# Conditioned channel mixing, windowed block-cache attention, adapter projection, residual

A Trainium2 kernel in raw Bass, and a series of changes to it. Each change is traced through the code, then its result is given.

Five engine programs run the same slot schedule through `run_slots`: slots -8 to 7 unrolled, a hardware loop over sixteen slots at a time, and an unrolled tail to `LAST`. The tensor engine makes scores in `ps_u`, turns the exponentials in `ps_t`, multiplies by the values into `ps_o`, and runs the small steps (qT, keys, x2, x3, xa, x4) through the two banks of `ps_m`. The scalar engine does the exponentials and most PSUM copies, the vector engine the maxima, reciprocals, rotations and key copies, and the Pool and sync queues move gathered blocks, spills and outputs. Counting semaphores order everything: `place` numbers each small step within its bank, `s_full` and `s_empty` count fills and copies, and most other counts are a slot's own plus a multiple of `it`.

## The inputs

The reference program's inputs, by name, type and shape:

~~~text
x: float32 [128, 32, 256]
itok_B_1_198: int32 [128]
itok_Bx257_0_4111: int32 [128, 257]
itok_B_37_3939: int32 [128]
itok_B_0_7: int32 [128]
itok_B_0_6: int32 [128]
L0_cond_weights: float32 [200, 32, 32]
L1_cond_Wq: float32 [256, 256]
L1_cond_Wk: float32 [128, 256]
L1_cond_Wv: float32 [128, 256]
L1_cond_Wo: float32 [256, 256]
L1_cond_q_norm_scale: float32 [32]
L1_cond_k_norm_scale: float32 [32]
L1_cond_k_blocks: float32 [4112, 4, 16, 32]
L1_cond_v_blocks: float32 [4112, 4, 16, 32]
L2_cond_weights: float32 [8, 32, 32]
L3_cond_W: float32 [256, 256]
L3_cond_A: float32 [8, 16, 256]
L3_cond_Bm: float32 [8, 256, 16]
L3_cond_scalings: float32 [8]
~~~

## The kernel

This version passes the check below. Parts that the changes do not touch are left out, as marked.

~~~python
import math
from contextlib import ExitStack
import concourse.bass as bass
from concourse import mybir
def cond_resid_kernel(
    nc, x, cond, table, kvlen, subj, adapt, w0, wq, wk, wv, wo, qscale, kscale, k_blocks, v_blocks, w2, w3, a3, b3, s3, out
):
    f32, bf16, i32 = mybir.dt.float32, mybir.dt.bfloat16, mybir.dt.int32
    ALU = mybir.AluOpType
    ACT = mybir.ActivationFunctionType
    AX = mybir.AxisListType
    B, C, T = x.shape
    NBLK = table.shape[1]
    POOL_BLOCKS, G, BLOCK, HD = k_blocks.shape
    H = wq.shape[0] // HD
    HPG = H // G
    KVD = G * HD
    WINDOW = 128
    W = 11
    WP = 12
    KEYS = W * BLOCK
    GB = 8
    ROWS = GB * W
    NG = B // GB
    TB = 128 // C
    NT = B // TB
    NS = (C + BLOCK - 2) // BLOCK + 1
    NW = NS * B
    HB = BLOCK // 2
    HK = HB * W
    NA, RANK = a3.shape[0], a3.shape[1]
    SCALE = 256.0 ** -0.5
    EPS = 1e-6
    SKIP = 16384.0
    DROP = 1048576.0
    NEG = -1e30
    HALF = HD // 2
# ... lines 38 to 41 left out
    q_d = nc.dram_tensor("q_spill", [NT, 128, T], f32, kind="Internal").ap()
    v_d = nc.dram_tensor("values_by_group", [NG, BLOCK, ROWS, KVD], f32, kind="Internal").ap()
    x1_d = nc.dram_tensor("x1_spill", [NT, 128, T], f32, kind="Internal").ap()
    w0_d = nc.dram_tensor("w0_picked", [B, C * C], f32, kind="Internal").ap()
    w2_d = nc.dram_tensor("w2_picked", [B, C * C], f32, kind="Internal").ap()
    new_d = nc.dram_tensor("written_blocks", [NW * BLOCK, 2 * KVD], f32, kind="Internal").ap()
# ... lines 48 to 50 left out
    with ctx:
        def sb(name, shape, dt=f32):
            return ctx.enter_context(nc.sbuf_tensor(name, shape, dt))
        def sem(name):
            return ctx.enter_context(nc.semaphore(name))
# ... lines 56 to 84 left out
        SPILLS = 12
# ... lines 86 to 171 left out
        def kv_tile(n):
            return old_by_tile[:, n - 8, :] if 8 <= n < 24 else kv[:, n % 8, :]
# ... lines 174 to 181 left out
        QUERIES = list(range(8, 24)) + list(range(2)) + list(range(24, NT)) + list(range(2, 8))
        spilled = [n for n in QUERIES if n >= 4]
        def q1_tile(n):
            if n < 4:
                return q1s[n] if n < 2 else qs[n - 2]
            u = spilled.index(n) % SPILLS
            return q1s[2 + u] if u < 4 else xin[u - 4][:, :] if u < 8 else x1s[u - 8]
        ps_u = [ctx.enter_context(nc.psum_tensor(f"score_banks{i}", [128, 2, 512], f32)) for i in range(2)]
        ps = [ps_u[i // 2][:, i % 2, :] for i in range(4)] + [
            ctx.enter_context(nc.psum_tensor(f"bank{i}", [128, 512], f32)) for i in range(4, 8)]
        ps_t, ps_o, ps_m = ps[4], ps[5], [ps[6], ps[7]]
        NORM_AT = TB * HPG * C
# ... lines 194 to 235 left out
        def load_bd(queue, part):
            tiles = slice(part * NT // 4, part * NT // 4 + NT // 4)
            by_tile = w0_d.rearrange("(n f) (c d) -> f c n d", f=TB, d=C)
            for f in range(TB):
                queue.dma_start(bd[C * f:C * f + C, tiles, C * f:C * f + C], by_tile[f, :, tiles, :]).then_inc(s_bd0[part], 16)
        block = ctx.enter_context(nc.Block())
        mark = {}
        cmark_iota, cmark_ones, cmark_masks = 5, 6, 9
        cmark_all = cmark_masks + 4 + HALF
        PREP = {0: [("k0", None)], 1: [("k1", None)], 3: [("qT", 0)], 4: [("k2", None)], 5: [("k3", None)], 7: [("qT", 1)]}
        FIRST_PREP = {0: [("qT", 0)], 1: [("qT", 1)], 2: [("k0", None)], 3: [("k1", None)], 4: [("k2", None)],
                      5: [("k3", None)]}
        FIN = {3: ("x2", 7), 0: ("x3", 8), 1: ("xa", 9), 2: ("x4", 10)}
        LAST = 4 * (NT - 1) + 11
        BANK = {"x4": 0, "qT": 0, "x3": 1, "x2": 1, "xa": 1, "k0": 0, "k1": 0, "k2": 0, "k3": 0}
        def fin_step(k):
            kind, lag = FIN[k % 4]
            n = (k - lag) // 4
            return [(kind, n)] if 0 <= n < NT else []
        def prep_steps(k):
            grp, table = k // 8 + 1, PREP if k >= 0 else FIRST_PREP
            if not 0 <= grp < NG:
                return []
            return [(kind, grp if u is None else 2 * grp + u) for kind, u in table.get(k % 8, [])]
        def rope_slots(n):
            first = 8 * (n // 2 - 1)
            if n == 2:
                return first, first + 1, first + 2
            return (first + 2, first + 3, first + 4) if n % 2 else (first - 2, first, first + 1)
        def rope_tiles(k, stage):
            return [n for n in range(2, NT) if rope_slots(n)[stage] == k]
        FIRST_KEYS = [(f"k{i}", 0) for i in range(4)]
        place = {}
        served = [0, 0]
        for k in range(-8, LAST + 1):
# ... lines 271 to 274 left out
        PER_LOOP = [16, 12]
        LOOPS = B // 16 - 2
        EARLY = 4
        ROPE = 6
        def rope_of_tile(tile):
            return tile - 2
        def misc(step, it):
            bank, before = place[step]
            return bank, before + PER_LOOP[bank] * it
        def await_bank(eng, step, it):
            bank, before = misc(step, it)
            if not isinstance(before, int) or before > 0:
                eng.wait_ge(s_empty[bank], before)
        def await_step(eng, step, it):
            bank, before = misc(step, it)
            eng.wait_ge(s_full[bank], before + 1)
        def await_copied(eng, step, it):
            bank, before = misc(step, it)
            eng.wait_ge(s_empty[bank], before + 1)
        def await_keys(eng, grp, it):
            last = {place[(f"k{i}", grp)][0]: (f"k{i}", grp) for i in range(4)}
            for step in last.values():
                await_copied(eng, step, it)
        def reordered_piece(i, which, piece):
            at = slice(4 * piece, 4 * piece + 4)
            return (new[i][0:ROWS, at, which, :].rearrange("p o (g d) -> p g o d", g=G),
                    old[i][0:ROWS, which, :].rearrange("p (g o d) -> p g o d", g=G, o=BLOCK)[:, :, at, :])
        def pieces_in_slot(k, by_slot):
            if k in (2, 3):
                return 0, (2 * (k - 2), 2 * (k - 2) + 1)
            kk = k + EARLY
            if k < 4 or kk // 8 + 2 >= NG:
                return 0, ()
            return kk // 8 % 2, by_slot.get(k % 8, ())
        def await_refill(eng, k, it, values):
            kk = max(k, 0) + EARLY
            i, fills = kk // 8 % 2, it + kk // 16 + 1
            eng.wait_ge(s_gold[i], 32 * fills + 32)
            if values:
                eng.wait_ge(s_vst[i], 16 * fills)
            else:
                await_keys(eng, kk // 8, it)
        def run_slots(eng, slot):
            for k in range(-8, 8):
                slot(0, k)
            with eng.Fori(0, LOOPS) as it:
                for k in range(8, 24):
                    slot(it, k)
            for k in range(8 + 16 * LOOPS, LAST + 1):
                slot(0, k)
        @block.vector
        def _(dve):
            v = nc.vector
            done = [0]
            def put(ins):
                done[0] += 1
                ins.then_inc(s_dset, 1)
            def settled():
                dve.wait_ge(s_dset, done[0])
# ... lines 334 to 411 left out
            BIG = 12582912.0
            TWO_PI = 2.0 * math.pi
# ... lines 414 to 416 left out
            PI = 3.1415925
# ... lines 418 to 499 left out
                def shaped(ap):
                    return ap.rearrange("p (a h d) -> p a h d", a=outer, d=HD)
                def cut(ap, lo, hi):
                    return ap[:, :, :, lo:hi]
                def over_heads(ap, lo, hi):
                    one = ap[:, :, lo:hi].unsqueeze(2) if ap.shape[1] == outer else ap[:, :, lo:hi].unsqueeze(1)
                    return one.broadcast_to([128, outer, inner, hi - lo])
# ... lines 507 to 525 left out
            def first_pieces(i):
                dve.wait_ge(s_gold[i], 32)
                dve.wait_ge(s_qp, 1 + QUERIES.index((23, NT - 1)[i]))
                for piece in range(4):
                    v.tensor_copy(*reordered_piece(i, 0, piece)).then_inc(s_order[i], 1)
            def look_up_block(w):
                v.scalar_tensor_tensor(pick[:, :], iota[:, 0:NBLK], slots[:, NS + w:NS + w + 1], tab[:, :], ALU.is_equal, ALU.mult,
                                       accum_out=blk[:, NS + w:NS + w + 1]).then_inc(s_look, 1)
# ... lines 534 to 537 left out
            def keys_of(p):
                tiles = old_by_tile[:, 2 * p - 8:2 * p - 6, :] if 4 <= p < 12 else kv[:, 2 * p % 8:2 * p % 8 + 2, :]
                return tiles[:, :, 0:KVD].rearrange("p a (h d) -> p a h d", d=HD)
            def source_of(i):
                return keys_of(i) if i < NT // 2 else q1s[i - NT // 2].rearrange("p (g h d) -> p g h d", g=G, d=HD)
            def rope_tables(i):
                which, tiles = (1, slice(2 * i, 2 * i + 2)) if i < NT // 2 else (0, slice(i - NT // 2, i - NT // 2 + 1))
                return ctab[:, which, tiles, :], stab[:, which, tiles, :]
# ... lines 546 to 550 left out
            def kwait(upto):
                dve.wait_ge(s_krope, upto)
# ... lines 553 to 556 left out
                    def shaped(ap):
                        return ap.rearrange("p (a h d) -> p a h d", a=outer, d=HD)
                    def over_heads(ap, lo, hi):
                        one = ap[:, :, lo:hi].unsqueeze(2) if ap.shape[1] == outer else ap[:, :, lo:hi].unsqueeze(1)
                        return one.broadcast_to([128, outer, inner, hi - lo])
# ... lines 562 to 613 left out
            def scale_queries(it, n):
                scale_by_rstd(qr[n % 2][:, :].rearrange("p (h g d) -> p g h d", g=G, d=HD), s_qrd, rope_of_tile(4 * it + n), n % 2)
# ... lines 616 to 654 left out
            def band(half):
                tiles = slice(NT // 2 * half, NT // 2 * half + NT // 2)
                dve.wait_ge(s_pen1, NT // 2 * half + NT // 2)
                v.tensor_scalar(pens[:, tiles, :], pens[:, tiles, :], (WINDOW / 2.0) ** 2, None, ALU.is_gt).then_inc(s_pen, 1)
# ... lines 659 to 668 left out
            first_pieces(1)
            def copy_keys(it, k):
                for kind, n in prep_steps(k):
                    bank, _ = misc((kind, n), it)
                    if kind in ("k0", "k1", "k2", "k3"):
                        await_step(dve, (kind, n), it)
                        o = 4 * int(kind[1])
                        v.tensor_copy(kT[n % 2][:, :, o:o + 4, :].rearrange("p f o w -> p o f w"),
                                      ps_m[bank][:, 0:4 * ROWS].rearrange("p (o w f) -> p o f w", o=4, w=W)).then_inc(s_empty[bank], 1)
            def slot(it, k):
                b = 16 * it + k
                if k % 2 == 0 and 0 <= k < B:
                    dve.wait_ge(s_qk, 8 * it + k // 2 + 1)
                    for half in range(2):
                        v.tensor_reduce(nmax[:, k // 2 % 2, 2 * half:2 * half + 2], ps_u[half][:, :, 0:KEYS], AX.X, ALU.max,
                                        negate=True).then_inc(s_max, 1)
                if k % 2 == 0 and 0 <= k // 2 - 1 < B // 2:
                    j = k // 2 - 1
# ... lines 687 to 689 left out
                    if j >= 2:
                        dve.wait_ge(s_nt, 8 * it + j - 1)
                    v.tensor_copy(rrep[:, j % 2, :].rearrange("p (g d) -> p g d", g=G),
                                  rrec[:, j % 2, :].unsqueeze(2).broadcast_to([128, G, HD])).then_inc(s_rrep, 1)
                if k % 4 == 2 and 0 <= (k - 6) // 4 < NT:
                    n = (k - 6) // 4
                    dve.wait_ge(s_ntc, 4 * it + n + 1)
                    dve.wait_ge(s_pv, 8 * it + 2 * n + 2)
                    v.tensor_tensor(oT[n % 2][:, :, :, :].rearrange("p h f t -> p f h t"),
                                    ps_o[:, 0:NORM_AT].rearrange("p (f h t) -> p f h t", f=TB, h=HPG),
                                    norm[n % 2][:, :].rearrange("p (f h t) -> p f h t", f=TB, h=HPG), ALU.mult).then_inc(s_oc, 1)
                for kind, n in fin_step(k):
                    bank, _ = misc((kind, n), it)
                    if kind == "x3":
                        await_step(dve, (kind, n), it)
                        v.tensor_copy(x3T[n % 2][:, :, :].rearrange("p c t -> p (c t)"), ps_m[bank][:, 0:T]).then_inc(s_empty[bank], 1)
                if k % 2 == 0 and k >= 0:
                    copy_keys(it, k)
                for n in rope_tiles(k, 2):
                    scale_queries(it, n)
                for n in rope_tiles(k, 1):
                    rotate_queries(it, n, (1,))
                for n in rope_tiles(k, 0):
                    if k < 4:
                        dve.wait_ge(s_qc, QUERIES.index(n) + 1)
                    else:
                        dve.wait_ge(s_q[n % 2], 16 * (2 * it + n // 2) - 16)
                    rotate_queries(it, n, (0,))
                if k < 0:
                    copy_keys(it, k)
                if k == 1:
                    band(1)
                i, pieces = pieces_in_slot(k, {6: (0, 1), 7: (2, 3)})
                for piece in pieces:
                    if piece == 0:
                        await_refill(dve, k, it, False)
                    v.tensor_copy(*reordered_piece(i, 0, piece)).then_inc(s_order[i], 1)
                for kind, n in fin_step(k):
                    bank, _ = misc((kind, n), it)
                    if kind == "x2":
                        dve.wait_ge(s_x1[n % 4], 16 * (it + n // 4) + 16)
                        await_step(dve, (kind, n), it)
                        v.tensor_tensor(x2s[n % 2][:, :], ps_m[bank][:, 0:T], xin[n % 4][:, :], ALU.add).then_inc(s_empty[bank], 1)
                    if kind == "xa":
                        await_step(dve, (kind, n), it)
                        v.tensor_tensor(xam[n % 2][:, :].rearrange("p (f t) -> p f t", f=TB),
                                        ps_m[bank][:, 0:128].rearrange("p (f t) -> p f t", f=TB),
                                        amask[:, bass.ds(16 * it + 4 * n, TB)].unsqueeze(2).broadcast_to([128, TB, C]),
                                        ALU.mult).then_inc(s_empty[bank], 1)
                if k % 2 == 1 and k > 0:
                    copy_keys(it, k)
            run_slots(dve, slot)
        @block.gpsimd
        def _(pool):
            made = [0]
            def make(ins):
                made[0] += 1
                ins.then_inc(s_cchain, 1)
            def settled():
                pool.wait_ge(s_cchain, made[0])
# ... lines 750 to 757 left out
            def pick_weights(i, s_idx, idx, w):
                pool.wait_ge(s_idx, 16)
                pool.indirect_dma_start(out=wpick[i][:, :], out_offset=None, in_=w.rearrange("s c d -> s (c d)"),
                                        in_offset=bass.IndirectOffsetOnAxis(ap=idx[:, 0:1], axis=0),
                                        bounds_check=w.shape[0] - 1, oob_is_err=False).then_inc(s_pick[i], 16)
            pick_weights(0, s_cond, cond_i, w0)
            make(pool.memset(ones[:, :], 1.0))
# ... lines 765 to 783 left out
            for i in range(2):
                if i == 1:
                    pick_weights(1, s_subj, subj_i, w2)
                    pool.wait_ge(s_pickw[0], 16)
                for j, src in enumerate((k_old, v_old)):
                    pool.indirect_dma_start(out=old[i][:, j, :], out_offset=None, in_=src,
                                            in_offset=bass.IndirectOffsetOnAxis(ap=base_idx[:, i:i + 1], axis=0),
                                            bounds_check=POOL_BLOCKS - 1, oob_is_err=False).then_inc(s_bg[2 * i + j], 16)
            pool.wait_ge(s_bdz, 1)
            for part in (2, 3):
                load_bd(pool, part)
            pool.wait_ge(s_w3, 32)
            for r in range(2):
                at = wnat[:, 12 + 3 * r, :]
                pool.tensor_tensor(out=at, in0=at, in1=ident[:, :], op=ALU.add).then_inc(s_w3i, 1)
            def past_waits():
                pool.sem_inc(s_passed, 1)
            def rstd(index, i):
                pool.wait_ge(s_ms, index + 1)
                pool.tensor_tensor(out=rms[:, i, 2, :], in0=rms[:, i, 1, :], in1=halfpow[:, :], op=ALU.pow).then_inc(s_rstd, 1)
            def scatter_pair(p):
                pool.wait_ge(s_kr, p + 1)
                past_waits()
                for n in (2 * p, 2 * p + 1):
                    landed = s_scat[n] if n < 8 else s_scat_mid if n < 24 else s_scat_end
                    pool.indirect_dma_start(out=new_d, out_offset=bass.IndirectOffsetOnAxis(ap=tok_idx[:, n:n + 1], axis=0),
                                            in_=kv_tile(n), in_offset=None,
                                            bounds_check=NW * BLOCK - 1, oob_is_err=False).then_inc(landed, 16)
            def fetch_old(i, idx):
                for j, src in enumerate((k_old, v_old)):
# ... lines 814 to 820 left out
            def stage_index(i, j, g2):
                past_waits()
                pool.tensor_copy(g_idx[0:ROWS, 2 * i + j:2 * i + j + 1], rd_idx[0:ROWS, j, bass.ds(g2, 1)]).then_inc(s_gix[j], 1)
# ... lines 824 to 854 left out
            for i in range(2):
                pool.wait_ge(s_order[i], 8)
                past_waits()
                fetch_new(i, rd_idx[0:ROWS, 1, i:i + 1])
                if i == 0:
                    fetch_old(0, rd_idx[0:ROWS, 0, 2:3])
            def slot(it, k):
                b = 16 * it + k
                for n in rope_tiles(k, 0):
                    rstd(rope_of_tile(4 * it + n), n % 2)
                if k == 0:
                    pool.wait_ge(s_vst[0], 16)
                    past_waits()
                    fetch_old(1, rd_idx[0:ROWS, 0, 3:4])
                if k == 4:
                    pool.wait_ge(s_gnew[0], 16)
                    gather_new(0, 2, 16)
                kk = k + EARLY
                i, j, grp = (kk // 8) % 2, kk % 8, kk // 8 + 2
                if j == 4 and k > 0 and grp < NG:
                    fills = it + kk // 16 + 1
                    pool.wait_ge(s_gnew[i], 16 * fills)
                    gather_new(i, 2 * it + grp, 8 * fills + 8)
                if k % 8 == 5 and k >= 0 and k // 8 + 4 < NG:
                    gather_old(k // 8 % 2, 2 * it + k // 8 + 4)
            run_slots(pool, slot)
        @block.sync
        def _(sp):
            column = "(b u) -> b u"
            sp.dma_start(kvlen_i[:, :], kvlen.rearrange(column, u=1)).then_inc(s_len, 16)
            sp.dma_start(cond_i[:, :], cond.rearrange(column, u=1)).then_inc(s_cond, 16)
            sp.dma_start(table_i[:, :], table).then_inc(s_tab, 16)
            sp.dma_start(subj_i[:, :], subj.rearrange(column, u=1)).then_inc(s_subj, 16)
            for u in range(4):
                sp.dma_start(xin[u][:, :], x_t[u, :, :]).then_inc(s_xin[u], 16)
            sp.wait_ge(s_dset, mark["w0"])
            sp.dma_start(w0_d, wpick[0][:, :]).then_inc(s_pickw[0], 16)
            sp.wait_ge(s_bdz, 1)
            sp.wait_ge(s_pickw[0], 16)
            load_bd(sp, 0)
            def past_waits():
                sp.sem_inc(s_sp_passed, 1)
            for n in range(NT):
# ... lines 898 to 907 left out
                if n == 12:
                    sp.wait_ge(s_dset, mark["w1"])
                    sp.dma_start(w2_d, wpick[1][:, :]).then_inc(s_pickw[1], 16)
            def store_values(i, g):
                sp.dma_start(v_d[g, :, :, :].rearrange("o r d -> r o d"), new[i][0:ROWS, :, 1, :]).then_inc(s_vst[i], 16)
# ... lines 913 to 916 left out
            for u in range(2):
                sp.sem_inc(s_out[u], 16)
            for i, n in enumerate(QUERIES):
                if n >= 4:
                    sp.wait_ge(s_qc, i + 1)
                    sp.dma_start(q_d[n, :, :], q1_tile(n)).then_inc(s_qsp[spilled.index(n) % SPILLS], 16)
            for i in range(2):
                sp.wait_ge(s_gnew[i], 16)
                store_values(i, i)
            sp.wait_ge(s_vst[0], 16)
            load_values(0, 0)
            for u in range(SPILLS):
                sp.wait_ge(s_qsp[u], 16 * len(spilled[u::SPILLS]))
            for u in range(4):
                sp.wait_ge(s_spill[u], 16 * (NT // 4))
            for u in range(4):
                sp.dma_start(xin[u][:, :], x1_d[u, :, :]).then_inc(s_x1[u], 16)
            def slot(it, k):
                grp = k // 8 + 1
                for n in rope_tiles(k, 2):
                    if n + 2 < NT:
                        sp.wait_ge(s_rope, ROPE * rope_of_tile(4 * it + n) + ROPE)
                        past_waits()
                        sp.dma_start(qs[n % 2][:, :], q_d[4 * it + n + 2, :, :]).then_inc(s_q[n % 2], 16)
                if k in (5, 11) or k > 11 and k % 8 == 3 and grp < NG:
                    sp.wait_ge(s_vst[grp % 2], 16 * (it + grp // 2) + 16)
                    if grp >= 2:
                        past_waits()
                        sp.wait_ge(s_pv, 8 * it + GB // 2 * (grp - 1))
                    past_waits()
                    load_values(grp % 2, 2 * it + grp)
                for kind, n in fin_step(k):
                    if kind == "x2" and n + 4 < NT:
                        await_copied(sp, (kind, n), it)
                        sp.dma_start(xin[n % 4][:, :], x1_d[4 * it + n + 4, :, :]).then_inc(s_x1[n % 4], 16)
                    if kind == "x4":
                        await_copied(sp, (kind, n), it)
                        sp.dma_start(out_t[4 * it + n, :, :], x4s[n % 2][:, :]).then_inc(s_out[n % 2], 16)
                if k % 8 == 5 and k > 0 and k // 8 + 2 < NG:
                    grp = k // 8 + 2
                    sp.wait_ge(s_gnew[grp % 2], 16 * (it + grp // 2) + 16)
                    past_waits()
                    store_values(grp % 2, 2 * it + grp)
# ... lines 960 to 963 left out
        def _(act):
            a = nc.scalar
            halves = "o (c d) -> o c d"
            act.wait_ge(s_cchain, 1)
            a.activation(bd[:, :, :].rearrange("p n d -> p (n d)"), zcol[:, :].broadcast_to([128, NT * 128]), ACT.Copy).then_inc(s_bdz, 1)
            act.dma_start(wnat[:, 0:2, :], wk.rearrange(halves, c=2)).then_inc(s_wk, 16)
            act.dma_start(wnat[:, 2:4, :], wv.rearrange(halves, c=2)).then_inc(s_wk, 16)
# ... lines 971 to 974 left out
            for at, w, s_w in ((4, wq, s_wq), (8, wo, s_wo), (12, w3, s_w3)):
                for r in range(2):
                    rows = w[128 * r:128 * r + 128, :]
                    act.dma_start(wnat[:, at + 2 * r:at + 2 * r + 2, :], rows.rearrange(halves, c=2)).then_inc(s_w, 16)
            act.dma_start(wnat[:, 16:18, :], a3.rearrange("a r (c d) -> (a r) c d", c=2)).then_inc(s_ab, 16)
            def copy_weights(i, dst, src):
                act.wait_ge(s_wt, i + 1)
                a.activation(dst[:, :, :].rearrange("p c o -> p (c o)"), src[:, :], ACT.Copy).then_inc(s_wtc, 1)
            for i, dst in enumerate((wkvT, wqT)):
                copy_weights(i, dst, ps[i])
            act.wait_ge(s_bdz, 1)
            act.wait_ge(s_pickw[0], 16)
            load_bd(act, 1)
            act.wait_ge(s_dset, mark["angles"])
# ... lines 989 to 993 left out
            act.wait_ge(s_trig, 3)
            a.activation(trig[:, 0, :, :], trig[:, 0, :, :], ACT.Copy, scale=-2.0, bias=1.0).then_inc(s_trig, 1)
            def permute_base(i, j):
                act.wait_ge(s_bg[2 * i + j], 16)
                a.activation(new[i][:, :, j, :].rearrange("p o (g d) -> p g o d", g=G),
                             old[i][:, j, :].rearrange("p (g o d) -> p g o d", g=G, o=BLOCK), ACT.Copy).then_inc(s_perm, 1)
                if j == 1:
                    act.wait_ge(s_perm, 2)
                    act.dma_start(new_rows[0], new[i][:, :, :, :].rearrange("p o k c -> p (o k c)")).then_inc(s_bs[i], 16)
            def copy_x1T(n):
                act.wait_ge(s_l0, n + 1)
                if n in (8, 24):
                    act.wait_ge(s_bs[n // 16], 16)
                a.activation(x1T_tile(n).rearrange("p c t -> p (c t)"), ps[n % 2][:, 0:T], ACT.Copy).then_inc(s_xtc, 1)
            def copy_kv_x1(n):
                act.wait_ge(s_kvp, n + 1)
                if n == 8:
                    act.wait_ge(s_permd, 2)
                if n >= 24:
                    act.wait_ge(s_scat[n - 24], 16)
                a.activation(kv_tile(n), ps[4 + n % 2][:, 0:2 * KVD], ACT.Copy).then_inc(s_kvc, 1)
                if n >= 4:
                    act.wait_ge(s_spill[n % 4], 16 * (n // 4))
                a.activation(x1s[n % 4][:, :], ps[2 + n % 2][:, 0:T], ACT.Copy).then_inc(s_x1c, 1)
            def squares(i, src):
                if i > 0:
# ... lines 1020 to 1026 left out
            def root(i):
                act.wait_ge(s_kms, i + 1)
                a.activation(kn[:, i % 2, 2, :], kn[:, i % 2, 1, :], ACT.Sqrt).then_inc(s_sqrt, 1)
            def regroup_wo():
                act.wait_ge(s_wo, 32)
                act.wait_ge(s_wt, 1)
                for r in range(2):
                    a.activation(wnat[:, 2 * r:2 * r + 2, :].rearrange("p h (g d) -> p h g d", g=G),
                                 wnat[:, 8 + 2 * r:10 + 2 * r, :].rearrange("p b c -> p (b c)").rearrange("p (g h d) -> p h g d", g=G, h=HPG),
                                 ACT.Copy).then_inc(s_woh, 1)
            LATE_WEIGHTS = {8: (2, woT, ps[7]), 10: (3, w3T, ps[6]), 12: (4, abT, ps[7])}
            a.activation(qr[1][:, :], zcol[:, :].broadcast_to([128, T]), ACT.Copy).then_inc(s_zero, 1)
            act.wait_ge(s_zero, 1)
            act.dma_start(new_rows[1].rearrange("b (o c) -> b o c", c=T), qr[1][:, :].unsqueeze(1).broadcast_to([128, BLOCK, T])).then_inc(s_zfill, 16)
# ... lines 1041 to 1054 left out
                    copy_weights(*LATE_WEIGHTS[n])
            root(NT // 2 - 1)
            def first_pieces(i):
                act.wait_ge(s_gold[i], 32)
                for piece in range(4):
                    a.activation(*reordered_piece(i, 1, piece), ACT.Copy).then_inc(s_order[i], 1)
            by_tile = w2_d.rearrange("(n f) (c d) -> f c n d", f=TB, d=C)
            for i, n in enumerate(QUERIES):
                act.wait_ge(s_qp, i + 1)
                if n >= 4 and spilled.index(n) >= SPILLS:
                    act.wait_ge(s_qsp[spilled.index(n) % SPILLS], 16 * (spilled.index(n) // SPILLS))
                if n >= 4 and 8 <= spilled.index(n) < SPILLS:
                    act.wait_ge(s_spill[spilled.index(n) - 8], 16 * (NT // 4))
                a.activation(q1_tile(n), ps[i % 2][:, 0:T], ACT.Copy).then_inc(s_qc, 1)
                if i == 0:
                    act.wait_ge(s_dset, mark["second"])
# ... lines 1071 to 1073 left out
                if n < 2:
                    act.wait_ge(s_qc, i + 1)
                    squares(NT // 2 + n, q1s[n].rearrange("p (g h d) -> p g h d", g=G, d=HD))
                if n == 24:
                    root(NT // 2 + 1)
                    a.activation(exp_of_zero[:, :], zcol[:, :], ACT.Exp)
                if n == 11:
                    act.wait_ge(s_pickw[1], 16)
                    for f in range(TB):
                        act.dma_start(bd[C * f:C * f + C, :, C * f:C * f + C], by_tile[f]).then_inc(s_bd2, 16)
                if n == 0:
                    first_pieces(0)
                if n == NT - 1:
                    first_pieces(1)
            V_PIECES = {4: (0,), 5: (1,), 6: (2,), 7: (3,)}
            def exponentials(it, k, half):
                if 0 <= k < B:
                    if half == 0 and k >= 4:
                        act.wait_ge(s_rec, 8 * it + k // 2 - 1)
                        act.wait_ge(s_pt, 16 * it + k - 2)
                    act.wait_ge(s_max, 16 * it + k + half + 1)
                    for i in range(2):
                        g = 2 * half + i
                        last = a.activation(pex[:, k // 2 % 2, g, :], ps_u[half][:, i, 0:KEYS], ACT.Exp,
                                            bias=nmax[:, k // 2 % 2, g:g + 1], accum_out=rsum[:, k // 2 % 2, g:g + 1])
                    last.then_inc(s_exp, 1)
            def copy_turned(it, k, half):
                if 0 <= k // 2 - 1 < B // 2:
                    if half == 0 and k >= 4:
                        act.wait_ge(s_pv, 8 * it + k // 2 - 1)
                    act.wait_ge(s_pt, 16 * it + k - 1 + half)
                    a.activation(pT[:, 2 * half:2 * half + 2, :, :].rearrange("p g c r -> p (g c r)"), ps_t[0:HK, :],
                                 ACT.Copy).then_inc(s_ptc, 1)
            def slot(it, k):
                b = 16 * it + k
                if k % 4 == 2 and 0 <= (k - 6) // 4 < NT:
                    n = (k - 6) // 4
                    act.wait_ge(s_nt, 8 * it + 2 * n + 2)
                    if n >= 2:
                        act.wait_ge(s_oc, 4 * it + n - 1)
                    a.activation(norm[n % 2][:, :], ps_o[:, NORM_AT:2 * NORM_AT], ACT.Copy).then_inc(s_ntc, 1)
                i, pieces = pieces_in_slot(k, V_PIECES)
                if k % 2 == 0:
                    exponentials(it, k, 0)
                    copy_turned(it, k, 0)
                    exponentials(it, k, 1)
                for kind, n in fin_step(k - 1):
                    bank, _ = misc((kind, n), it)
                    if kind == "x4":
                        if k >= 11:
                            act.wait_ge(s_out[n % 2], 16 * (2 * it + n // 2) + 16)
                        await_step(act, (kind, n), it)
                        a.activation(x4s[n % 2][:, :], ps_m[bank][:, 0:T], ACT.Copy).then_inc(s_empty[bank], 1)
                if k % 2 == 1:
                    copy_turned(it, k - 1, 1)
                for piece in pieces:
                    if piece == 0:
                        await_refill(act, k, it, True)
                    a.activation(*reordered_piece(i, 1, piece), ACT.Copy).then_inc(s_order[i], 1)
                for kind, n in prep_steps(k):
                    bank, _ = misc((kind, n), it)
                    m = ps_m[bank]
                    if kind == "qT":
                        await_step(act, (kind, n), it)
                        a.activation(qT[n // 2 % 2][:, TB * (n % 2):TB * (n % 2) + TB, :, :],
                                     m[:, 0:HPG * 128].rearrange("p (h f t) -> p f h t", h=HPG, f=TB),
                                     ACT.Copy, scale=SCALE).then_inc(s_empty[bank], 1)
            run_slots(act, slot)
        @block.tensor
        def _(pe):
            mm, turn_over = nc.tensor.matmul, nc.tensor.transpose
            def turn_weights(i, bank):
                o = bank[:, :].rearrange("p (c o) -> p c o", c=2)
                for c in range(2):
# ... lines 1148 to 1159 left out
            def row_in_every_partition(s_done):
                mm(ps[6][:, 0:NW], ones[:, :], diag[:, :, :].rearrange("p s b -> p (s b)"), start=True, stop=True).then_inc(s_done, 1)
            def relay(rows, bank):
                for at, i in enumerate(rows):
# ... lines 1164 to 1184 left out
            def first_stage(n):
                if n % 8 == 0:
                    pe.wait_ge(s_bd0[n // 8], 16 * TB)
                pe.wait_ge(s_xin[n % 4], 16 * (n // 4) + 16)
                if n >= 2:
# ... lines 1190 to 1207 left out
            for n in range(NT):
# ... lines 1209 to 1225 left out
                if n == 29:
                    pe.wait_ge(s_wtc, 5)
                    pe.wait_ge(s_dset, mark["reads"])
                    for j in range(2):
                        mm(ps[7][0:ROWS, NG * j:NG * j + NG], gspread[:, j, :, :].rearrange("p w f -> p (w f)"), of_group[:, :],
                           start=True, stop=True)
                    mm(ps[7][:, 128:128 + B], ones[:, :], adiag[:, :], start=True, stop=True).then_inc(s_reads, 1)
            for i, n in enumerate(QUERIES):
                if i >= 2:
# ... lines 1235 to 1244 left out
            pe.wait_ge(s_pen, 1)
            def misc_step(it, kind, n):
                bank, _ = misc((kind, n), it)
                m = ps_m[bank]
                if kind == "qT":
                    pe.wait_ge(s_qrd, 4 * it + n + 1)
                    await_bank(pe, (kind, n), it)
                    for h in range(HPG):
                        last = turn_over(m[:, 128 * h:128 * h + 128],
                                         qr[n % 2][:, 128 * h:128 * h + 128], ident[:, :])
                if kind[0] == "k":
                    i, o0 = n % 2, 4 * int(kind[1])
                    if kind == "k0":
                        pe.wait_ge(s_gnew[i], 16 * (it + n // 2) + 16)
                    await_bank(pe, (kind, n), it)
                    for o in range(4):
                        last = turn_over(m[:, ROWS * o:ROWS * o + ROWS], new[i][0:ROWS, o0 + o, 0, :], ident[0:ROWS, 0:ROWS])
                if kind == "x2":
                    pe.wait_ge(s_oc, 4 * it + n + 1)
                    await_bank(pe, (kind, n), it)
                    for h in range(HPG):
                        last = mm(m[:, 0:T], oT[n % 2][:, h, :, :].rearrange("p f t -> p (f t)"), woT[:, h, :],
                                  start=(h == 0), stop=(h == HPG - 1))
                if kind == "x3":
                    if n == 0:
                        pe.wait_ge(s_bd2, 16 * TB)
                    await_copied(pe, ("x2", n), it)
                    await_bank(pe, (kind, n), it)
                    for c in range(2):
                        last = mm(m[:, 128 * c:128 * c + 128], x2s[n % 2][:, 128 * c:128 * c + 128],
                                  bd[:, bass.ds(4 * it + n, 1), :].rearrange("p a b -> p (a b)"), start=True, stop=True)
                if kind == "xa":
                    await_copied(pe, ("x3", n), it)
                    await_bank(pe, (kind, n), it)
                    for c in range(2):
                        last = mm(m[:, 0:128], abT[:, 0, 128 * c:128 * c + 128], x3T[n % 2][:, c, :], start=(c == 0), stop=(c == 1))
                if kind == "x4":
                    await_copied(pe, ("xa", n), it)
                    await_bank(pe, (kind, n), it)
                    for c in range(2):
                        mm(m[:, 0:T], x3T[n % 2][:, c, :], w3T[:, c, :], start=(c == 0), stop=False)
                    last = mm(m[:, 0:T], xam[n % 2][:, :], abT[:, 1, :], start=False, stop=True)
                last.then_inc(s_full[bank], 1)
            def turn_half(it, k, half):
                pe.wait_ge(s_exp, 16 * it + k - 1 + half)
                if k >= 4 or half == 1:
                    pe.wait_ge(s_ptc, 16 * it + k - 2 + half)
                for i in range(2):
                    for c in range(2):
                        at = 128 * (2 * i + c)
                        last = turn_over(ps_t[0:HK, at:at + 128], pex[:, (k // 2 - 1) % 2, 2 * half + i, HK * c:HK * c + HK], ident[:, :])
                last.then_inc(s_pt, 1)
            def penalties(it, k, half):
                if k >= 2:
                    pe.wait_ge(s_exp, 16 * it + k - 1 + half)
                for i in range(2):
                    mm(ps_u[half][:, i, 0:KEYS], mask_sel[:, k // 2 % 2, :],
                       pens[:, bass.ds(4 * it + k // 4, 1), :].rearrange("p a k -> p (a k)"), start=True, stop=False)
            def slot(it, k):
                b = 16 * it + k
                if k % 2 == 0 and 0 <= k < B:
                    grp, f, n = k // 8, k % 8, k // 4
                    if k == 4:
                        pe.wait_ge(s_pen, 2)
                    if k % 4 == 0:
                        await_copied(pe, ("qT", n), it)
                    if f == 0:
                        await_keys(pe, grp, it)
                    if k == 0:
                        penalties(it, k, 0)
                    penalties(it, k, 1)
                    for f2 in range(2):
                        for g in range(G):
                            rows = slice(HD * g, HD * g + HD)
                            last = mm(ps_u[g // 2][HPG * C * f2:HPG * C * f2 + HPG * C, g % 2, 0:KEYS],
                                      qT[grp % 2][rows, f + f2, :, :].rearrange("p h t -> p (h t)"),
                                      kT[grp % 2][rows, f + f2, :, :].rearrange("p o w -> p (o w)"), start=False, stop=True)
                    last.then_inc(s_qk, 1)
                if k % 2 == 0 and 0 <= k - 4 < B:
                    kb = k - 4
                    pe.wait_ge(s_ptc, b - 2)
                    if kb % GB == 0:
                        pe.wait_ge(s_vin[kb // GB % 2], 32 * (it + kb // 16) + 32)
                    if kb % 4 == 0 and kb >= 4:
                        pe.wait_ge(s_oc, 4 * it + kb // 4)
                    if kb % 4 == 2:
                        pe.wait_ge(s_ntc, 4 * it + kb // 4 + 1)
                    for f2 in range(2):
                        f = kb % GB + f2
                        col = HPG * C * (f % TB)
                        for c in range(2):
                            for g in range(G):
                                last = mm(ps_o[HD * g:HD * g + HD, col:col + HPG * C], vg[kb // GB % 2][:, c, f, HD * g:HD * g + HD],
                                          pT[:, g, c, HPG * C * f2:HPG * C * f2 + HPG * C], start=(c == 0), stop=(c == 1))
                    last.then_inc(s_pv, 1)
                if k % 2 == 1 and 0 < k < B - 1:
                    penalties(it, k + 1, 0)
                if 0 <= k // 2 - 1 < B // 2:
                    turn_half(it, k - k % 2, k % 2)
                for kind, n in fin_step(k) + prep_steps(k):
                    misc_step(it, kind, n)
                if k % 2 == 1 and 0 <= k // 2 - 1 < B // 2:
                    j = k // 2 - 1
                    pe.wait_ge(s_rrep, 8 * it + j + 1)
                    at = NORM_AT + 128 * (j % 2)
                    turn_over(ps_o[:, at:at + 128], rrep[:, j % 2, :], ident[:, :]).then_inc(s_nt, 1)
            run_slots(pe, slot)
_INS = ["x", "itok_B_1_198", "itok_Bx257_0_4111", "itok_B_37_3939", "itok_B_0_7", "itok_B_0_6", "L0_cond_weights", "L1_cond_Wq",
        "L1_cond_Wk", "L1_cond_Wv", "L1_cond_Wo", "L1_cond_q_norm_scale", "L1_cond_k_norm_scale", "L1_cond_k_blocks",
        "L1_cond_v_blocks", "L2_cond_weights", "L3_cond_W", "L3_cond_A", "L3_cond_Bm", "L3_cond_scalings"]
_OUTS = [((128, 32, 256), "float32")]
def kernel(**inputs):
# ... lines 1357 to 1362 left out
    for name in _INS:
        a = _np.ascontiguousarray(inputs[name])
        arrays[f"in_{name}_dram"] = a
        args.append(nc.dram_tensor(f"in_{name}_dram", a.shape, _mybir.dt.from_np(a.dtype), kind="ExternalInput").ap())
    for i, (shape, dtype) in enumerate(_OUTS):
        dt = _mybir.dt.from_np(_np.dtype(dtype))
        args.append(nc.dram_tensor(f"out_{i}_dram", shape, dt, kind="ExternalOutput").ap())
# ... lines 1370 to 1373 left out
~~~

## The check

Each version is built for the chip and then run in the instruction-level simulator with its race detector on. The run must end, and the outputs must be finite and agree with the reference within bounds. A version can fail by a data race (a PSUM bank conflict among them), a semaphore race, a deadlock, NaN or inf, wrong values, a read of memory that it has not written, or a refusal by the build. The simulator fills memory that was never written with NaN and refuses most reads of bytes that still belong to an earlier tile.

## Change 1, to the kernel above

~~~diff
--- before.py
+++ after.py
@@ -1106,12 +1106,6 @@
                                  ACT.Copy).then_inc(s_ptc, 1)
             def slot(it, k):
                 b = 16 * it + k
-                if k % 4 == 2 and 0 <= (k - 6) // 4 < NT:
-                    n = (k - 6) // 4
-                    act.wait_ge(s_nt, 8 * it + 2 * n + 2)
-                    if n >= 2:
-                        act.wait_ge(s_oc, 4 * it + n - 1)
-                    a.activation(norm[n % 2][:, :], ps_o[:, NORM_AT:2 * NORM_AT], ACT.Copy).then_inc(s_ntc, 1)
                 i, pieces = pieces_in_slot(k, V_PIECES)
                 if k % 2 == 0:
                     exponentials(it, k, 0)
@@ -1126,6 +1120,12 @@
                         a.activation(x4s[n % 2][:, :], ps_m[bank][:, 0:T], ACT.Copy).then_inc(s_empty[bank], 1)
                 if k % 2 == 1:
                     copy_turned(it, k - 1, 1)
+                if k % 4 == 1 and 0 <= (k - 5) // 4 < NT:
+                    n = (k - 5) // 4
+                    act.wait_ge(s_nt, 8 * it + 2 * n + 2)
+                    if n >= 2:
+                        act.wait_ge(s_oc, 4 * it + n - 1)
+                    a.activation(norm[n % 2][:, :], ps_o[:, NORM_AT:2 * NORM_AT], ACT.Copy).then_inc(s_ntc, 1)
                 for piece in pieces:
                     if piece == 0:
                         await_refill(act, k, it, True)
@@ -1300,6 +1300,12 @@
                 for i in range(2):
                     mm(ps_u[half][:, i, 0:KEYS], mask_sel[:, k // 2 % 2, :],
                        pens[:, bass.ds(4 * it + k // 4, 1), :].rearrange("p a k -> p (a k)"), start=True, stop=False)
+            def turn_norm(it, k):
+                if 0 <= k // 2 - 1 < B // 2:
+                    j = k // 2 - 1
+                    pe.wait_ge(s_rrep, 8 * it + j + 1)
+                    at = NORM_AT + 128 * (j % 2)
+                    turn_over(ps_o[:, at:at + 128], rrep[:, j % 2, :], ident[:, :]).then_inc(s_nt, 1)
             def slot(it, k):
                 b = 16 * it + k
                 if k % 2 == 0 and 0 <= k < B:
@@ -1341,13 +1347,12 @@
                     penalties(it, k + 1, 0)
                 if 0 <= k // 2 - 1 < B // 2:
                     turn_half(it, k - k % 2, k % 2)
+                if k % 4 == 1:
+                    turn_norm(it, k)
                 for kind, n in fin_step(k) + prep_steps(k):
                     misc_step(it, kind, n)
-                if k % 2 == 1 and 0 <= k // 2 - 1 < B // 2:
-                    j = k // 2 - 1
-                    pe.wait_ge(s_rrep, 8 * it + j + 1)
-                    at = NORM_AT + 128 * (j % 2)
-                    turn_over(ps_o[:, at:at + 128], rrep[:, j % 2, :], ident[:, :]).then_inc(s_nt, 1)
+                if k % 4 == 3:
+                    turn_norm(it, k)
             run_slots(pe, slot)
 _INS = ["x", "itok_B_1_198", "itok_Bx257_0_4111", "itok_B_37_3939", "itok_B_0_7", "itok_B_0_6", "L0_cond_weights", "L1_cond_Wq",
         "L1_cond_Wk", "L1_cond_Wv", "L1_cond_Wo", "L1_cond_q_norm_scale", "L1_cond_k_norm_scale", "L1_cond_k_blocks",
~~~

The scalar engine's norm copy moves from the start of slots with k % 4 == 2 to the slot before, and the rrep transpose, now in turn_norm, precedes misc_step where k % 4 == 1. Two things are to be checked: whether the s_nt count awaited there is reached without the tensor engine needing a later scalar instruction, and whether accesses to ps_o and norm[n % 2] stay ordered.

Number the tiles n through the whole run. The norm copy of tile n, in scalar slot k = 4n + 5, waits `s_nt` for 2n + 2, which the transpose j = 2n + 1 supplies in tensor slot 4n + 5. Ahead of that transpose the slot waits on `s_exp` from `exponentials` and `s_ptc` from `copy_turned(it, k - 1, 0)`, both issued by scalar slot k - 1, and on `s_rrep` from vector slot k - 1. The misc steps now come after it. No later scalar instruction is needed.

That transpose also follows the value matmuls of slot 4n + 4, which wait `s_oc` for n, so the vector read of `ps_o` for tile n - 1 is over. Matmuls complete in program order, so `s_nt` covers every earlier write. The next write, kb = 4n + 2 in slot 4n + 6, waits `s_ntc` for n + 1, as does the `oT` product. Transpose j = 2n stays behind `misc_step`, where x2 of tile n - 1 waits `s_oc` for n. The last reader of `norm[n % 2]`, the product of tile n - 2, lies behind those same `s_oc` counts.

Verdict: it passes the check.

Result: the version passed the check.

## Change 2, to the kernel above

~~~diff
--- before.py
+++ after.py
@@ -1085,7 +1085,7 @@
                     first_pieces(0)
                 if n == NT - 1:
                     first_pieces(1)
-            V_PIECES = {4: (0,), 5: (1,), 6: (2,), 7: (3,)}
+            V_PIECES = {5: (0, 1), 7: (2, 3)}
             def exponentials(it, k, half):
                 if 0 <= k < B:
                     if half == 0 and k >= 4:
@@ -1327,8 +1327,6 @@
                         pe.wait_ge(s_vin[kb // GB % 2], 32 * (it + kb // 16) + 32)
                     if kb % 4 == 0 and kb >= 4:
                         pe.wait_ge(s_oc, 4 * it + kb // 4)
-                    if kb % 4 == 2:
-                        pe.wait_ge(s_ntc, 4 * it + kb // 4 + 1)
                     for f2 in range(2):
                         f = kb % GB + f2
                         col = HPG * C * (f % TB)
@@ -1346,6 +1344,8 @@
                 if k % 2 == 1 and 0 <= k // 2 - 1 < B // 2:
                     j = k // 2 - 1
                     pe.wait_ge(s_rrep, 8 * it + j + 1)
+                    if j % 2 == 0 and j >= 2:
+                        pe.wait_ge(s_ntc, 4 * it + j // 2)
                     at = NORM_AT + 128 * (j % 2)
                     turn_over(ps_o[:, at:at + 128], rrep[:, j % 2, :], ident[:, :]).then_inc(s_nt, 1)
             run_slots(pe, slot)
~~~

The value pieces are regrouped into slots 5 and 7, and the tensor engine's s_ntc wait moves from the value matmuls with kb % 4 == 2 to the rrep transposes with even j. Two things are to be checked: whether the matmuls into ps_o are ordered against the scalar engine's norm read of that bank, and whether await_refill precedes every write of new[i] by the pieces.

The norm copy for n = 0 opens scalar slot 6. It waits `s_nt` for 2, given by the transposes at the end of tensor slots 3 and 5, and reads `ps_o` from column `NORM_AT` up. In tensor slot 6 the value matmuls with kb = 2 write `ps_o` at `col` = 2 * HPG * C, below `NORM_AT`. Their slot waits `s_exp` for 6, from scalar slot 4, and `s_ptc` for b - 2 = 4, which is `copy_turned(it, 4, 1)` in scalar slot 5. Both come before the norm copy in scalar order. The relocated `s_ntc` wait first applies at j = 2, the end of tensor slot 7, after these matmuls.

So write and read may overlap. The columns differ, but the Trainium skill's PSUM page makes any two engines on one bank and quadrant collide whichever bytes they touch, and both cover the same partitions.

In slots 5 and 7, kk is 9 and 11, so i is 1 in both. Piece 0 calls `await_refill` in slot 5, ahead of all four pieces, and that place holds. The kernel breaks at the kb = 2 matmuls.

Verdict: it fails with a data race.

Result: the version failed with a data race.

~~~text
PsumBankConflict: PSUM bank conflict (core 0): PE WRITE(bank5) and the earlier Activation READ(bank5) both use PSUM bank 5, partitions 0-31, and nothing orders them: the earlier instruction is Activation instruction #269 and engine PE is only synchronized with Activation instructions through #266. Two engines may not access one 2048-byte PSUM bank within the same 32-partition quadrant at the same time, reads included and whether or not their bytes overlap (here partitions 0-127 on Activation and 0-31 on PE): the bank is one single-ported RAM per partition and the hardware does not arbitrate. On trn2 the NEFF runs to completion and NRT reports TRAINIUM_NC_ERROR_TYPE_PSUM_COLLISION (NRT_EXEC_COMPLETED_WITH_ERR, code 1004), a colliding read can return corrupted data and a colliding Activation or DVE write is mostly dropped; measured for every pairing of a PE write, an Activation read or write and a DVE read or write in one block, clean across quadrants and across banks. Order the two with a semaphore wait, or put them on different banks. (neuron-cc's scheduler fences such pairs, in a pass concourse does not run; Tile serializes the accesses to each PSUM bank.)
[cut]
~~~

## Change 3, on top of change 1

~~~diff
--- before.py
+++ after.py
@@ -242,8 +242,8 @@
         mark = {}
         cmark_iota, cmark_ones, cmark_masks = 5, 6, 9
         cmark_all = cmark_masks + 4 + HALF
-        PREP = {0: [("k0", None)], 1: [("k1", None)], 3: [("qT", 0)], 4: [("k2", None)], 5: [("k3", None)], 7: [("qT", 1)]}
-        FIRST_PREP = {0: [("qT", 0)], 1: [("qT", 1)], 2: [("k0", None)], 3: [("k1", None)], 4: [("k2", None)],
+        PREP = {0: [("k0", None)], 1: [("qT", -1), ("k1", None)], 4: [("k2", None)], 5: [("qT", 0), ("k3", None)]}
+        FIRST_PREP = {0: [("qT", 0)], 2: [("k0", None)], 3: [("k1", None)], 4: [("k2", None)],
                       5: [("k3", None)]}
         FIN = {3: ("x2", 7), 0: ("x3", 8), 1: ("xa", 9), 2: ("x4", 10)}
         LAST = 4 * (NT - 1) + 11
@@ -254,14 +254,13 @@
             return [(kind, n)] if 0 <= n < NT else []
         def prep_steps(k):
             grp, table = k // 8 + 1, PREP if k >= 0 else FIRST_PREP
-            if not 0 <= grp < NG:
-                return []
-            return [(kind, grp if u is None else 2 * grp + u) for kind, u in table.get(k % 8, [])]
+            steps = [(kind, grp if u is None else 2 * grp + u) for kind, u in table.get(k % 8, [])]
+            return [(kind, n) for kind, n in steps if 0 <= n < (NT if kind == "qT" else NG)]
         def rope_slots(n):
             first = 8 * (n // 2 - 1)
             if n == 2:
                 return first, first + 1, first + 2
-            return (first + 2, first + 3, first + 4) if n % 2 else (first - 2, first, first + 1)
+            return (first + 2, first + 3, first + 4) if n % 2 else (first - 2, first, first + 3)
         def rope_tiles(k, stage):
             return [n for n in range(2, NT) if rope_slots(n)[stage] == k]
         FIRST_KEYS = [(f"k{i}", 0) for i in range(4)]
@@ -675,6 +674,12 @@
                         o = 4 * int(kind[1])
                         v.tensor_copy(kT[n % 2][:, :, o:o + 4, :].rearrange("p f o w -> p o f w"),
                                       ps_m[bank][:, 0:4 * ROWS].rearrange("p (o w f) -> p o f w", o=4, w=W)).then_inc(s_empty[bank], 1)
+            def key_pieces(it, k):
+                i, pieces = pieces_in_slot(k, {5: (0,), 6: (1,), 7: (2, 3)})
+                for piece in pieces:
+                    if piece == 0:
+                        await_refill(dve, k, it, False)
+                    v.tensor_copy(*reordered_piece(i, 0, piece)).then_inc(s_order[i], 1)
             def slot(it, k):
                 b = 16 * it + k
                 if k % 2 == 0 and 0 <= k < B:
@@ -698,13 +703,13 @@
                     v.tensor_tensor(oT[n % 2][:, :, :, :].rearrange("p h f t -> p f h t"),
                                     ps_o[:, 0:NORM_AT].rearrange("p (f h t) -> p f h t", f=TB, h=HPG),
                                     norm[n % 2][:, :].rearrange("p (f h t) -> p f h t", f=TB, h=HPG), ALU.mult).then_inc(s_oc, 1)
+                if k % 2 == 0 and k >= 0:
+                    copy_keys(it, k)
                 for kind, n in fin_step(k):
                     bank, _ = misc((kind, n), it)
                     if kind == "x3":
                         await_step(dve, (kind, n), it)
                         v.tensor_copy(x3T[n % 2][:, :, :].rearrange("p c t -> p (c t)"), ps_m[bank][:, 0:T]).then_inc(s_empty[bank], 1)
-                if k % 2 == 0 and k >= 0:
-                    copy_keys(it, k)
                 for n in rope_tiles(k, 2):
                     scale_queries(it, n)
                 for n in rope_tiles(k, 1):
@@ -933,7 +938,7 @@
                 sp.dma_start(xin[u][:, :], x1_d[u, :, :]).then_inc(s_x1[u], 16)
             def slot(it, k):
                 grp = k // 8 + 1
-                for n in rope_tiles(k, 2):
+                for n in rope_tiles(k, 1):
                     if n + 2 < NT:
                         sp.wait_ge(s_rope, ROPE * rope_of_tile(4 * it + n) + ROPE)
                         past_waits()
@@ -1085,7 +1090,7 @@
                     first_pieces(0)
                 if n == NT - 1:
                     first_pieces(1)
-            V_PIECES = {4: (0,), 5: (1,), 6: (2,), 7: (3,)}
+            V_PIECES = {5: (0, 1), 7: (2, 3)}
             def exponentials(it, k, half):
                 if 0 <= k < B:
                     if half == 0 and k >= 4:
@@ -1118,6 +1123,14 @@
                             act.wait_ge(s_out[n % 2], 16 * (2 * it + n // 2) + 16)
                         await_step(act, (kind, n), it)
                         a.activation(x4s[n % 2][:, :], ps_m[bank][:, 0:T], ACT.Copy).then_inc(s_empty[bank], 1)
+                for kind, n in prep_steps(k):
+                    bank, _ = misc((kind, n), it)
+                    m = ps_m[bank]
+                    if kind == "qT":
+                        await_step(act, (kind, n), it)
+                        a.activation(qT[n // 2 % 2][:, TB * (n % 2):TB * (n % 2) + TB, :, :],
+                                     m[:, 0:HPG * 128].rearrange("p (h f t) -> p f h t", h=HPG, f=TB),
+                                     ACT.Copy, scale=SCALE).then_inc(s_empty[bank], 1)
                 if k % 2 == 1:
                     copy_turned(it, k - 1, 1)
                 if k % 4 == 1 and 0 <= (k - 5) // 4 < NT:
@@ -1130,14 +1143,6 @@
                     if piece == 0:
                         await_refill(act, k, it, True)
                     a.activation(*reordered_piece(i, 1, piece), ACT.Copy).then_inc(s_order[i], 1)
-                for kind, n in prep_steps(k):
-                    bank, _ = misc((kind, n), it)
-                    m = ps_m[bank]
-                    if kind == "qT":
-                        await_step(act, (kind, n), it)
-                        a.activation(qT[n // 2 % 2][:, TB * (n % 2):TB * (n % 2) + TB, :, :],
-                                     m[:, 0:HPG * 128].rearrange("p (h f t) -> p f h t", h=HPG, f=TB),
-                                     ACT.Copy, scale=SCALE).then_inc(s_empty[bank], 1)
             run_slots(act, slot)
         @block.tensor
         def _(pe):
@@ -1345,11 +1350,15 @@
                     last.then_inc(s_pv, 1)
                 if k % 2 == 1 and 0 < k < B - 1:
                     penalties(it, k + 1, 0)
+                queries = [step for step in prep_steps(k) if step[0] == "qT"]
+                keys = [step for step in prep_steps(k) if step[0] != "qT"]
+                for kind, n in queries:
+                    misc_step(it, kind, n)
                 if 0 <= k // 2 - 1 < B // 2:
                     turn_half(it, k - k % 2, k % 2)
                 if k % 4 == 1:
                     turn_norm(it, k)
-                for kind, n in fin_step(k) + prep_steps(k):
+                for kind, n in keys + fin_step(k) if k % 2 == 0 else fin_step(k) + keys:
                     misc_step(it, kind, n)
                 if k % 4 == 3:
                     turn_norm(it, k)
~~~

The qT steps move to slots 1 and 5, even tiles' scale_queries moves two slots later from tile 4 on, the qs refill follows rope stage 1, and several engines' steps are reordered. Two things are to be checked: whether the tensor engine's uses of ps_m follow the per-bank order counted in place, and whether s_rope, s_qrd and the qr and rms buffers serve the intended tile under rope_slots.

From slot 0 on, `PREP` puts two steps in one slot only at slots 1 and 5 of each eight: a qT and then a key, both bank 0. The tensor engine issues `queries` first and `keys` later, with xa, bank 1, between. In even slots a key (bank 0) meets only x3 (bank 1), and x4 has its slot alone. Each bank therefore sees the tables' order. The key's `await_bank` needs the qT copy, which the scalar engine now makes before `copy_turned` and the norm copy; it needs only transposes issued ahead of `turn_half`.

For n from 1, qT n stands in slot 4n - 3 and waits `s_qrd` for n + 1. An even tile from 4 on is scaled in slot 4n - 5 and the odd tile after it in slot 4n - 4, so counts follow tile order. Tile n + 2 starts in slot 4n - 2. Just before, in slot 4n - 3, the vector engine's `await_step` for that slot's key counts past qT n in `s_full[0]`. The old tile's scaling and transposes thus precede reuse of `qr[n % 2]` and its `rms` half. The refill of `qs[n % 2]` keeps its `s_rope` count; only its issue slot moves.

Verdict: it passes the check.

Result: the version passed the check.

## Change 4, to the kernel above

~~~diff
--- before.py
+++ after.py
@@ -1085,7 +1085,7 @@
                     first_pieces(0)
                 if n == NT - 1:
                     first_pieces(1)
-            V_PIECES = {4: (0,), 5: (1,), 6: (2,), 7: (3,)}
+            V_PIECES = {5: (0, 1), 7: (2, 3)}
             def exponentials(it, k, half):
                 if 0 <= k < B:
                     if half == 0 and k >= 4:
@@ -1346,6 +1346,8 @@
                 if k % 2 == 1 and 0 <= k // 2 - 1 < B // 2:
                     j = k // 2 - 1
                     pe.wait_ge(s_rrep, 8 * it + j + 1)
+                    if j % 2 == 0 and j >= 2:
+                        pe.wait_ge(s_ntc, 4 * it + j // 2)
                     at = NORM_AT + 128 * (j % 2)
                     turn_over(ps_o[:, at:at + 128], rrep[:, j % 2, :], ident[:, :]).then_inc(s_nt, 1)
             run_slots(pe, slot)
~~~

The value pieces are regrouped into slots 5 and 7, and the tensor engine waits on s_ntc before rrep transposes with even j from 2 on. Two things are to be checked: whether the count 4 * it + j // 2 is reached by norm copies that do not depend on that transpose, and whether await_refill in slot 5 covers all four pieces written to new[i].

For even j = 2m, with tiles counted through the run, the transpose stands at the end of tensor slot 4m + 3 and now waits `s_ntc` for m. That count is reached by the norm copy of tile m - 1, at the start of scalar slot 4m + 2. The copy waits `s_nt` for 2m, supplied by transpose j = 2m - 1 in tensor slot 4m + 1, so it does not depend on transpose 2m. The tensor engine has in fact met the same count already: the value matmuls with kb = 4m - 2, in slot 4m + 2, keep their wait `4 * it + kb // 4 + 1`, which is m. The new wait closes no circle, and the old one still guards `ps_o` against the norm read.

In slot 5, `pieces_in_slot` has kk = 9 and gives i = 1 with pieces 0 and 1; in slot 7, kk = 11 gives the same i with pieces 2 and 3. Piece 0 calls `await_refill`, which waits `s_gold[1]` for 64 and `s_vst[1]` for 16 before any of them issues. Slots 13 and 15 share i = 0 likewise. The sync queue's store in slot 5 concerns group 2, in `new[0]`, so it reads nothing that these pieces write.

Verdict: it passes the check.

Result: the version passed the check.
